# A change to a kernel

A Trainium2 kernel in Tile. Each change is traced through the code before it is run; then its result is given, and at the end why.

## The inputs

From the reference program:

~~~python
kernel_name = 'mk_gnn_preln_d1_gnn_r8_1a2732'
def setup_inputs(seed: int=0):
    np.random.seed(seed)
    _w = jnp.asarray
    def _rec_inputs():
        import jax
        import jax.numpy as jnp
        _gk = jax.random.key(seed)
        x = -0.0001394 + 0.9999 * jax.random.normal(jax.random.fold_in(_gk, 1), (6250, 768), jnp.float32)
        src = jax.random.randint(jax.random.fold_in(_gk, 2), (100000,), 0, 6250, jnp.int32)
        dst = jax.random.randint(jax.random.fold_in(_gk, 3), (100000,), 0, 6250, jnp.int32)
        _o = jnp.argsort(dst, stable=True)
        src = src[_o]
        dst = dst[_o]
        return (x, src, dst)
    x, src, dst = _rec_inputs()
    def _L0_gnn_setup():
        import jax, jax.numpy as jnp
        import numpy as np
        N = 6250
        E = 200000
        IN_DIM = 768
        HID = 256
        OUT_DIM = 768
        HEADS = 4
        NEG_SLOPE = 0.2
        def gat_conv(x, src, dst, W, a_src, a_dst, bias, heads):
            n = x.shape[0]
            h = (x @ W).reshape(n, heads, -1)
            alpha_s = (h * a_src[None]).sum(-1)
            alpha_d = (h * a_dst[None]).sum(-1)
            e = jax.nn.leaky_relu(alpha_s[src] + alpha_d[dst], NEG_SLOPE)
            m = jax.ops.segment_max(e, dst, num_segments=n)
            e = jnp.exp(e - m[dst])
            denom = jax.ops.segment_sum(e, dst, num_segments=n)
            alpha = e / (denom[dst] + 1e-16)
            out = jax.ops.segment_sum(h[src] * alpha[:, :, None], dst, num_segments=n)
            return out.reshape(n, -1) + bias
        key = jax.random.key(seed)
        ks = jax.random.split(key, 12)
        C1 = HID // HEADS
        x = jax.random.normal(ks[0], (N, IN_DIM), dtype=jnp.float32)
        edge_index = jax.random.randint(ks[1], (2, E), 0, N, dtype=jnp.int64)
        sc = lambda f: 1.0 / np.sqrt(f)
        W1 = jax.random.normal(ks[2], (IN_DIM, HEADS * C1), jnp.float32) * sc(IN_DIM)
        a_src1 = jax.random.normal(ks[3], (HEADS, C1), jnp.float32) * sc(C1)
        a_dst1 = jax.random.normal(ks[4], (HEADS, C1), jnp.float32) * sc(C1)
        b1 = jnp.zeros((HEADS * C1,), jnp.float32)
        W2 = jax.random.normal(ks[5], (HID, HID), jnp.float32) * sc(HID)
        a_src2 = jax.random.normal(ks[6], (1, HID), jnp.float32) * sc(HID)
        a_dst2 = jax.random.normal(ks[7], (1, HID), jnp.float32) * sc(HID)
        b2 = jnp.zeros((HID,), jnp.float32)
        Wm1 = jax.random.normal(ks[8], (HID, HID), jnp.float32) * sc(HID)
        bm1 = jnp.zeros((HID,), jnp.float32)
        Wm2 = jax.random.normal(ks[9], (HID, OUT_DIM), jnp.float32) * sc(HID)
        bm2 = jnp.zeros((OUT_DIM,), jnp.float32)
        return {'x': x, 'edge_index': edge_index, 'W1': W1, 'a_src1': a_src1, 'a_dst1': a_dst1, 'b1': b1, 'W2': W2, 'a_src2': a_src2, 'a_dst2': a_dst2, 'b2': b2, 'Wm1': Wm1, 'bm1': bm1, 'Wm2': Wm2, 'bm2': bm2}
    _L0_gnn_all = _L0_gnn_setup()
    _L0_gnn_in = {k: v for k, v in _L0_gnn_all.items() if k in ('W1', 'a_src1', 'a_dst1', 'b1', 'W2', 'a_src2', 'a_dst2', 'b2', 'Wm1', 'bm1', 'Wm2', 'bm2')}
    del _L0_gnn_all
    return {'x': x, 'src': src, 'dst': dst, 'L0_gnn_W1': _L0_gnn_in['W1'], 'L0_gnn_a_src1': _L0_gnn_in['a_src1'], 'L0_gnn_a_dst1': _L0_gnn_in['a_dst1'], 'L0_gnn_b1': _L0_gnn_in['b1'], 'L0_gnn_W2': _L0_gnn_in['W2'], 'L0_gnn_a_src2': _L0_gnn_in['a_src2'], 'L0_gnn_a_dst2': _L0_gnn_in['a_dst2'], 'L0_gnn_b2': _L0_gnn_in['b2'], 'L0_gnn_Wm1': _L0_gnn_in['Wm1'], 'L0_gnn_bm1': _L0_gnn_in['bm1'], 'L0_gnn_Wm2': _L0_gnn_in['Wm2'], 'L0_gnn_bm2': _L0_gnn_in['bm2']}
~~~

## The kernel

This version passes the check below. Parts that the changes do not touch are left out, as marked.

~~~python
from contextlib import ExitStack
from types import SimpleNamespace
import concourse.bass as bass
import concourse.tile as tile
from concourse import mybir
from concourse.bass import ds
from concourse.masks import make_identity
from concourse._compat import with_exitstack
F32 = mybir.dt.float32
BF16 = mybir.dt.bfloat16
I32 = mybir.dt.int32
AF = mybir.ActivationFunctionType
ALU = mybir.AluOpType
AX = mybir.AxisListType
P = 128
# ... lines 16 to 23 left out
NT = -(-N // P)
NQ = 4 * NT
TPG = 4
NG = NQ
# ... lines 28 to 36 left out
TPC = 8
# ... lines 38 to 41 left out
SOON_AT = {2 * g + 1: i for i, g in enumerate(SOON_GROUP)}
# ... lines 43 to 48 left out
NEXT_AT = {2 * g + 1: i for i, g in enumerate(NEXT_GROUP)}
# ... lines 50 to 52 left out
STEPS_AT = {t: [8 * t + 19 + k for k in (1, 2, 5, 8, 11, 14)] for t in range(NT - 2)}
# ... lines 54 to 79 left out
):
# ... lines 81 to 83 left out
    def pool(name, bufs, **kw):
        return ctx.enter_context(tc.tile_pool(name=name, bufs=bufs, **kw))
# ... lines 86 to 88 left out
    ps = edges_stack.enter_context(tc.tile_pool(name="ps", bufs=2, space=bass.MemoryType.PSUM))
# ... lines 90 to 92 left out
    ident = const.tile([P, P], F32, name="ident")
    make_identity(nc, ident)
# ... lines 95 to 109 left out
    both_ps = ps.tile([P, 4 * P], F32, name="iota_ps", bufs=1)
# ... lines 111 to 114 left out
    own_ps = part_ps(4 * P - at_ps[0])
# ... lines 116 to 139 left out
    for layer, H in heads.items():
        table[layer] = dram.tile([NT * P, TW[layer]], F32, name=f"table{layer}")
        sd[layer] = const.tile([P, NT, 2 * H], F32, name=f"sd{layer}")
    def with_scores(ps, wp, W, WT, A, K, H, name):
# ... lines 144 to 146 left out
        scores_in(ps, w, *loaded, K, H)
# ... lines 148 to 154 left out
    def scores_in(ps, w, wt, a, K, H, tag="e", bufs=None):
        nc.vector.tensor_copy(w[:, :, HID:], scores(ps, wt, a, K, H, tag, bufs))
    def scores(ps, wt, a, K, H, tag, bufs):
        p = ps.tile([P, K, 2 * H], F32, name="aps", tag=tag, **({"bufs": bufs} if bufs else {}))
# ... lines 159 to 163 left out
    def in_parts(eng, parts, f, a, b):
        eng.tensor_copy(parts[0], f)
        eng.tensor_sub(a, f, parts[0])
        eng.tensor_copy(parts[1], a)
        eng.tensor_sub(b, a, parts[1])
        eng.tensor_copy(parts[2], b)
# ... lines 170 to 184 left out
    def edge_places(ones):
        dst_i = ones.tile([P, NET], I32, name="dst_i")
        dri = ones.tile([NCH, CH], I32, name="dri")
        for to, of in ((src_i, src_cols), (dst_i, dst_cols), (dri, dst_rows)):
            nc.sync.dma_start(to, of)
            for _ in range(4):
# ... lines 191 to 200 left out
        for _ in range(13):
            yield
        drm = ones.tile([NCH, CH], BF16, name="drm")
        nc.scalar.activation(dst_f, dst_i, AF.Copy)
        yield
        for d, to in ((dst_i, dcol), (dri, drm)):
            nc.vector.tensor_scalar(d, d, PAD_DST | P - 1, None, ALU.bitwise_and)
            yield
            nc.scalar.activation(to, d, AF.Copy)
# ... lines 210 to 219 left out
    gp = edges_stack.enter_context(tc.tile_pool(name="gathered", bufs=AHEAD + 2))
# ... lines 221 to 226 left out
        return gp.tile([P, TPG, max(TW.values())], F32, name="G")[:, :, :TW[layer]]
    def pair_in(layer):
        if half_free[layer]:
            return half_free[layer].pop()
        G = rows_in(layer)
# ... lines 232 to 243 left out
    def soon_places(k):
        step, n = TPG * (SOON_GROUP[2] - SOON_GROUP[0]), len(SOON[k::2])
        assert all(b - a == step // TPG for a, b in zip(SOON_GROUP, SOON_GROUP[2:]))
        first = 2 * soon_pair[k]
        of = src_i[:, first:first + step * n].rearrange("p (n s) -> p n s", s=step)[:, :, :2]
        ok = soon_ok[:, k, :n]
        nc.vector.tensor_tensor(ok, of, soon_end[:, k, :n].unsqueeze(2).to_broadcast([P, n, 2]), ALU.is_lt)
        nc.vector.tensor_tensor(soon_i[:, k, :n], of, ok, ALU.mult)
# ... lines 252 to 259 left out
    def soon_away(held):
        for i in list(soon_G)[:max(len(soon_G) - held, 0)]:
            nc.sync.dma_start(soon_d[i], soon_G.pop(i).rearrange("p t c -> p (t c)"))
# ... lines 263 to 277 left out
    def present(pool, ok):
        d = pool.tile([P, P], F32, name="present", bufs=2)
        nc.scalar.activation(d, ident, AF.Copy, scale=ok)
        return d
    def soon_missing(pool, G, k):
        if 0 <= k < 2 * len(SOON):
            i, t = divmod(k, 2)
            there, hit = SOON[i], soon_hit.pop(k)
            assert not any(T in renewed for T in range(there, NT))
            d = present(pool, soon_ok[:, i % 2, i // 2, t:t + 1])
            soon_p[k] = ps.tile([P, NW[1]], F32, name="missing1", tag="n")
# ... lines 289 to 292 left out
    def soon_whole(G, k):
        if 0 <= k < 2 * len(SOON):
            i, t = divmod(k, 2)
            nc.scalar.activation(G[soon_pair[i] // 2][:, 2 + t, :NW[1]], soon_p.pop(k), AF.Copy)
# ... lines 297 to 301 left out
    def next_places(i):
        of = src_i[:, 2 * next_pair[i]:2 * next_pair[i] + 2]
        nc.vector.tensor_scalar(next_ok[:, i], of, float(NEXT[i] * P), None, ALU.is_lt)
        nc.vector.tensor_tensor(next_i[:, i], of, next_ok[:, i], ALU.mult)
# ... lines 306 to 312 left out
    def next_away():
        for i in range(len(NEXT)):
            nc.sync.dma_start(next_d[i], next_G.pop(i))
# ... lines 316 to 327 left out
    def next_missing(pool, G, i, t):
        there, hit = NEXT[i], next_hit.pop((i, t))
        d = present(pool, next_ok[:, i, t:t + 1])
        next_p[i, t] = ps.tile([P, NW[2]], F32, name="missing2", tag="n")
# ... lines 332 to 335 left out
    def next_whole(G, i, t):
        nc.scalar.activation(G[next_pair[i] // 2][:, 2 + t, :NW[2]], next_p.pop((i, t)), AF.Copy)
    def next_steps(g, pool, G):
        for i, at in enumerate(NEXT_GROUP):
            if g == at - 10:
                next_sources(pool, i)
            for t in range(2):
                first = at - 6 + 4 * t
# ... lines 344 to 350 left out
    with tc.tile_pool(name="w1p", bufs=1) as wp, tc.tile_pool(name="x1", bufs=6) as xp, \
            tc.tile_pool(name="wk1", bufs=3) as wk, tc.tile_pool(name="once", bufs=1) as ones:
        xs, xTs, means, cents, rs = {}, {}, {}, {}, {}
        def fetch_x(i):
            xs[i], _ = load_x(xp, i)
# ... lines 356 to 360 left out
        def moments(i):
            xt = xs[i] if i in TURNED else xs.pop(i)
# ... lines 363 to 372 left out
        def spread_means(i):
            mv, rstd = means[i]
            if i in TURNED:
                c = wk.tile([P, KI, P], F32, name="cent", bufs=2)
                nc.vector.tensor_scalar(c.rearrange("p k n -> p (k n)"), xs.pop(i), mv[:, 0:1], 0.0,
                                        ALU.subtract, ALU.max)
                half = KI // 2
                turned = [ps.tile([P, half, P], F32, name="x_ps", tag=tag, bufs=1)
                          for tag in ("factors", "parts")]
                for k in range(KI):
                    nc.tensor.transpose(turned[k // half][:, k % half], c[:, k], ident)
                means[i] = turned, rstd
                return
            m_ps = ps.tile([P, P], F32, name="mean_ps", tag="n")
            nc.tensor.transpose(m_ps, mv[:, 0:1].to_broadcast([P, P]), ident)
            means[i] = m_ps, rstd
        def centre(i):
            m_ps, rstd = means.pop(i)
            if i in TURNED:
                r = wk.tile([P, KI, P], F32, name="r", bufs=2)
                for k, half in enumerate(m_ps):
                    n = half.shape[1]
                    nc.scalar.activation(r[:, k * n:k * n + n], half, AF.Copy)
# ... lines 396 to 398 left out
            nc.vector.tensor_sub(c, xTs.pop(i), m_ps.unsqueeze(1).to_broadcast([P, KI, P]))
# ... lines 400 to 402 left out
        def features1(i):
            r, rstd = rs.pop(i)
            h_ps = ps.tile([P, HID + 8], F32, name="h_ps", tag="o", bufs=3)
# ... lines 406 to 411 left out
        def keep1(i, h_ps, rstd):
            row = kept[i]
            nc.scalar.activation(heads_row(row)[:, :, :HID // 4],
                                 h_ps[:, :HID].rearrange("p (h c) -> p h c", h=4), AF.Copy, scale=rstd)
            if i >= BARE:
                nc.scalar.activation(sd[1][:, i], h_ps[:, HID:], AF.Copy, scale=rstd)
                powers(row[:, RW[1]:RW[1] + 4], row[:, RW[1] + 4:NW[1]], sd[1][:, i, :4])
        def halve(of, a1b):
            ha = wk.tile([P, 8, HID // 4], F32, name="ha", bufs=2)
            nc.gpsimd.tensor_tensor(ha.rearrange("p (k h) c -> p k h c", k=2),
                                    of.unsqueeze(1).to_broadcast([P, 2, 4, HID // 4]), a1b, ALU.mult)
            for n in (HID // 8, HID // 16):
                hb = wk.tile([P, 8, n], F32, name=f"ha{n}", bufs=2 if n > 16 else 6)
                nc.gpsimd.tensor_tensor(hb, ha[:, :, :n], ha[:, :, n:], ALU.add)
                ha = hb
            return ha
        def scores1(i):
            nc.vector.tensor_reduce(sd[1][:, i], halves.pop(i), AX.X, ALU.add)
# ... lines 430 to 435 left out
        warm_ps = ps.tile([P, 4 * P], F32, name="warm_ps", tag="o", bufs=3)
        def warm(n):
            for _ in range(n):
# ... lines 439 to 451 left out
        def spread_a1():
            p = ps.tile([P, 4 * P], F32, name="a1_ps", tag="o", bufs=3)
            for k in range(4):
                nc.tensor.transpose(p[:, k * P:(k + 1) * P], a1c[:, k:k + 1].to_broadcast([P, P]), ident)
# ... lines 456 to 462 left out
        for i in range(NT):
            h = features1(i)
            if i == 0:
                a1_ps = spread_a1()
                centre(1)
                nc.scalar.activation(a1b.rearrange("p k h c -> p (k h c)"), a1_ps, AF.Copy)
                score_w = [halve(w1[:, k, :HID].rearrange("p (h c) -> p h c", h=4), a1b) for k in range(KI)]
                moments(2)
            elif i == 1:
# ... lines 472 to 491 left out
            if 3 <= i < 3 + KI // 2:
                for k in range(2 * i - 6, 2 * i - 4):
                    nc.vector.tensor_reduce(w1[:, k, HID:], score_w[k], AX.X, ALU.add)
# ... lines 495 to 510 left out
                nc.gpsimd.memset(row[:, NW[1]:], 0.0)
    def prepare(wk, layer, H):
        win = wk.tile([P, NG + 4, 3 * H if layer == 1 else 1], BF16 if layer == 1 else F32, name="win")
        own = wk.tile([P, NT, H], F32, name="own")
        with tc.tile_pool(name=f"prep{layer}", bufs=1) as tmp:
            return prepared(tmp, layer, H, win, own)
    def prepared(wk, layer, H, win, own):
        s, d = sd[layer][:, :, :H], sd[layer][:, :, H:]
        rho = wk.tile([P, NT, H], F32, name="rho")
        nc.scalar.activation(rho, d, AF.Exp, scale=SLOPE - 1.0)
        if layer == 1:
            parts = wk.tile([P, NT, H, 3], BF16, name="parts")
            nc.vector.tensor_copy(parts[:, :, :, 0], rho)
            r1 = wk.tile([P, NT, H], F32, name="r1")
            nc.vector.tensor_sub(r1, rho, parts[:, :, :, 0])
            nc.vector.tensor_copy(parts[:, :, :, 1], r1)
            r2 = wk.tile([P, NT, H], F32, name="r2")
            nc.vector.tensor_sub(r2, r1, parts[:, :, :, 1])
            nc.vector.tensor_copy(parts[:, :, :, 2], r2)
            pv = parts.rearrange("p n h k -> p n (h k)").unsqueeze(2)
        else:
            pv = rho.unsqueeze(2)
        for q in range(4):
            r = slice(32 * q, 32 * q + 32)
            to = win[r, q:q + NG].rearrange("p (n j) k -> p n j k", j=4)
            of = pv[r].to_broadcast([32, NT, 4, win.shape[2]])
            if q % 2:
                nc.scalar.activation(to, of, AF.Copy)
            else:
                nc.vector.tensor_copy(to, of)
        nc.vector.memset(win[64:96, 0:2], 0.0)
        nc.vector.memset(win[96:128, 0:3], 0.0)
        nc.vector.memset(win[0:32, NG:NG + 4], 0.0)
        e1 = wk.tile([P, NT, H], F32, name="e1")
        nc.scalar.activation(e1, s, AF.Exp)
        e2 = wk.tile([P, NT, H], F32, name="e2")
        nc.scalar.activation(e2, s, AF.Exp, scale=SLOPE)
        v = wk.tile([P, NT, H], F32, name="v")
        nc.vector.tensor_mul(v, e2, rho)
        nc.vector.tensor_max(own, v, e1)
        nc.vector.tensor_reduce(flags[:, layer - 1:layer], sd[layer].rearrange("p n k -> p (n k)"),
                                AX.X, ALU.max, apply_absolute_value=True)
        return SimpleNamespace(win=win, own=own)
    drow, mask = {}, {}
    at_end = []
    def rest(n):
        k = 0
        while k < (1 if at_end else n):
            k += 1
            yield 1
    def fetch_rows(r):
        n = min(2, NT - 2 * r) * 16 * P
        if n > 0:
            drow[r] = layer1.rows.tile([P, 32 * P], BF16, name="drow")
            nc.sync.dma_start(drow[r][:, :n], bcast(dmod_d, n, r * 32 * P))
    def layer_edges(layer, H, node, pre, matched, pre_pool):
        C = HID // H
        with tc.tile_pool(name=f"eg{layer}", bufs=6) as eg, \
                tc.tile_pool(name=f"hw{layer}", bufs=4 if layer == 1 else 11) as hwp, \
                tc.tile_pool(name=f"sum{layer}", bufs=4) as sums, \
                tc.tile_pool(name=f"sm{layer}", bufs=4) as sm:
# ... lines 572 to 581 stand in the diff
                          for tag in ("factors", "parts")]
            def tiles(g):
                return range(max(TPG * g, FIRST) - TPG * g, min(TPG * g + TPG, LAST) - TPG * g)
            def gather(g):
                if not 0 <= g < NG:
                    return
                at, back = (SOON_AT, soon_back) if layer == 1 else (NEXT_AT, next_back)
                G[g] = rows_in(layer)
                for t in tiles(g):
                    k = TPG * g + t
                    if k // 2 in at:
                        if t % 2 == 0:
                            back(at[k // 2], G[g][:, t:t + 2])
                        continue
                    n = min(P, LEAD + E - k * P)
                    if n < P:
                        nc.vector.memset(G[g][:, t], 0.0)
                    nc.gpsimd.indirect_dma_start(
                        out=G[g][:n, t], out_offset=None, in_=table[layer],
                        in_offset=bass.IndirectOffsetOnAxis(ap=src_i[:n, k:k + 1], axis=0))
            def both(u):
                return tiles(2 * u)[0], TPG + tiles(2 * u + 1)[-1] + 1
            def make_mask(u):
                if layer == 2 or not 0 <= u < NU:
                    return
                a, b = (t * P for t in both(u))
                mask[u] = layer1.masks.tile([P, 8 * P], BF16, name="mask")
                at = u % 4 * 8 * P
                nc.scalar.activation(mask[u][:, a:b], drow[u // 4][:, at + a:at + b], AF.Abs,
                                     bias=less_p)
                nc.scalar.activation(mask[u][:, a:b], mask[u][:, a:b], AF.Relu, bias=ones_c, scale=-1.0)
            def make_hot(g):
                if not 0 <= g < NG:
                    return
                T = tiles(g)
                k, n = TPG * g + T[0], len(T)
                hot[g] = (eg if layer == 1 else hwp).tile([P, TPG, P], F32, name="hot")
                nc.vector.tensor_tensor(
                    hot[g][:, T[0]:T[0] + n], iota_ps.unsqueeze(1).to_broadcast([P, n, P]),
                    dcol[:, k:k + n].unsqueeze(2).to_broadcast([P, n, P]), ALU.is_equal)
            def ranges(t):
                for u in (2 * t, 2 * t + 1):
                    a, b = both(u)
                    yield u, u % 2 * 8, a, b
            def meet(t):
                if t >= NT:
                    return
                if layer == 2:
                    for u in (2 * t, 2 * t + 1):
# ... lines 631 to 658 stand in the diff
                    return
                n, u = of.stop - of.start, g // 2
                Gg = G[g][:, of]
                if layer == 1:
                    e1, e2 = Gg[:, :, RW[1]:RW[1] + 4], Gg[:, :, RW[1] + 4:NW[1]]
                    at = TPG * (g % 4) + first
                    rho, v, w = (e_ps[g // 4][:, at:at + n, k * H:(k + 1) * H] for k in range(3))
                    nc.vector.tensor_mul(v, e2, rho)
                    nc.vector.tensor_max(w, v, e1)
                    hw = hwp.tile([P, TPG, H, C + 1], F32, name="hw")
                    nc.vector.tensor_mul(
                        hw[:, of], Gg[:, :, :RW[1]].rearrange("p t (h c) -> p t h c", h=H),
                        w.unsqueeze(3).to_broadcast([P, n, H, C + 1]))
                else:
                    row, e1, e2 = rho_ps[u // 2 % 2][:, u % 2], Gg[:, :, HID:HID + 1], Gg[:, :, HID + 2:NW[2]]
                    if one_by_one:
                        for k in range(of.start, of.stop):
                            nc.vector.tensor_scalar(u_ps[:, k % 2], row, e2[:, k - first],
                                                    e1[:, k - first], ALU.mult, ALU.max)
                            nc.vector.tensor_mul(hot[g][:, k], hot[g][:, k], u_ps[:, k % 2])
                    else:
                        for k in range(of.start, of.stop, 2):
                            m = min(2, of.stop - k)
                            a, b = e1[:, k - first:k - first + m], e2[:, k - first:k - first + m]
                            nc.vector.tensor_mul(u_ps[:, :m], row.unsqueeze(1).to_broadcast([P, m, P]),
                                                 b.to_broadcast([P, m, P]))
                            nc.vector.tensor_max(u_ps[:, :m], u_ps[:, :m], a.to_broadcast([P, m, P]))
                            nc.vector.tensor_mul(hot[g][:, k:k + m], hot[g][:, k:k + m], u_ps[:, :m])
                if u not in o_ps:
                    o_ps[u] = ps.tile([P, RW[layer]], F32, name="o_ps", tag="o", bufs=3)
                for k in range(of.start, of.stop):
                    r = (hw[:, k].rearrange("p h c -> p (h c)") if layer == 1 else
                         Gg[:, k - first, :RW[2]])
                    nc.tensor.matmul(o_ps[u], hot[g][:, k], r, start=(g % 2 == 0 and k == 0),
                                     stop=(g % 2 == 1 and k == tiles(g)[-1]))
            def pair(g, p):
                if g >= NG - 3:
                    group(g, 2 * p, 2, g == NG - 1)
                elif p == 1:
                    group(g, 0, TPG)
            done, run, late, begun = {}, {}, [], {}
            def take_sum(u):
                acc = sums.tile([P, RW[layer]], F32, name="acc")
                if u == 0:
                    nc.vector.tensor_copy(acc, o_ps.pop(u))
                else:
                    nc.vector.scalar_tensor_tensor(acc, run[0], keep[:, u % 2:u % 2 + 1],
                                                   o_ps.pop(u), ALU.mult, ALU.add)
                for Q in (2 * u - 1, 2 * u):
                    t, q = divmod(Q, 4)
                    if not 0 <= t < NT - 1:
                        continue
                    if q == 0:
                        done[t] = sums.tile([P, RW[layer]], F32, name="sum", bufs=3)
                    r = slice(32 * q, 32 * q + 32)
                    nc.scalar.activation(done[t][r], acc[r], AF.Copy)
                    if q == 3:
                        late.append(node.steps(t, done.pop(t)))
                        begun[late[-1]] = t
                run[0] = acc
                return acc
            def carry_over(acc):
                nc.vector.memset(acc[96:], 0.0)
                run[0] = node.whole(NT - 1, acc)
            def gather_up(u):
                if u == NU - 1:
                    late.append(node.steps(NT - 1, None, run[0], o_ps.pop(u)))
                    return
                acc = take_sum(u)
                if u == NU - 2:
                    carry_over(acc)
            def advance(g, half=0):
                if layer == 2:
                    for step in list(late):
                        at = STEPS_AT[begun[step]]
                        while at and at[0] <= 2 * g + half:
                            at.pop(0)
                            next(step, 0)
                        if not at:
                            late.remove(step)
                    return
                for _ in range(2 if NG - 4 <= g < NG - 2 else 1):
                    for step in list(late):
                        if next(step, 0) == 0:
                            late.remove(step)
            if layer == 1:
                fetch_rows(0)
# ... lines 746 to 752 stand in the diff
            make_hot(0)
            for g in range(AHEAD):
# ... lines 755 to 766 stand in the diff
                g = h // 2
                if h % 2 == 0:
                    return None
                if g % 2 and 5 <= g < NG - 6:
                    return (g - 5) // 2
                return {NG - 6: NU - 5, NG - 5: NU - 4, NG - 3: NU - 3}.get(g)
            def last_pairs():
                idle_ps = ps.tile([P, 4 * P], F32, name="idle_ps", tag="o", bufs=3)
                def stay_warm(n):
                    for _ in range(n):
                        nc.tensor.matmul(idle_ps, idle[:, :P], idle, start=True, stop=True)
                acc = take_sum(NU - 2)
                before, = late
                stay_warm(8)
                pair(NG - 2, 0)
                next(before)
                carry_over(acc)
                next(before)
                stay_warm(2)
                next(before)
                pair(NG - 2, 1)
                next(before)
                pair(NG - 1, 0)
                pair(NG - 1, 1)
                next(before)
                last = node.steps(NT - 1, None, run[0], o_ps.pop(NU - 1))
                for of in (last, last, before, last, before, before, last):
                    next(of, 0)
                late.clear()
            hot_at, made = {}, 1
            for g in range(NG):
                lead = 1 + (max(0, min(6, (g - NG + 25) // 3)) if layer == 2 else g >= NG - 4)
                hot_at[g] = range(made, min(NG, g + 1 + lead))
                made = hot_at[g].stop
            for g in range(NG):
                t, j = divmod(g, 4)
                if layer == 2 and g >= NG - 2:
                    if g == NG - 2:
                        last_pairs()
                    continue
                if g == NG - 2:
                    at_end.append(g)
                while gathered < min(NG, g + 1 + min(AHEAD, max(4, SHORT - g), max(2, SHORT + 19 - g))):
                    gather(gathered)
                    gathered += 1
                pair(g, 0)
                if g == NG - 1:
                    pair(g, 1)
                if g == NG - 2:
                    gather_up(NU - 2)
                advance(g)
                if taken_up(2 * g) is not None:
                    gather_up(taken_up(2 * g))
                for h in hot_at.get(g, ()):
# ... lines 821 to 841 stand in the diff
                            if g == hits_at + 3 + (k % 2 == 0):
                                soon_whole(G, k)
                            if g == hits_at:
                                soon_hits(pre_pool, k)
                            if g == hits_at + 1 + (k % 2 == 0):
                                soon_missing(pre_pool, G, k)
                        if g == at - 13:
                            soon_sources(pre_pool, i)
                else:
                    next_steps(g, pre_pool, G)
                if layer == 1 and 100 <= g < 100 + len(NEXT):
                    next_places(g - 100)
                if g < NG - 1:
                    pair(g, 1)
# ... lines 856 to 865 stand in the diff
            if layer == 1:
                gather_up(NU - 1)
                advance(NG)
            while late:
                advance(NG)
            at_end.clear()
    def turn(o, p):
        for j in range(KH):
            nc.tensor.transpose(p[:, j], o[:, j * P:(j + 1) * P], ident)
    def straighten(wk, layer, p):
        rT = wk.tile([P, KH, P], F32, name="rT")
        for j in range(KH):
            nc.scalar.activation(rT[:, j], p[:, j], AF.Relu, bias=bT[layer][:, j:j + 1])
        return rT
    with tc.tile_pool(name="w2p", bufs=1) as wp, tc.tile_pool(name="wk2", bufs=2) as wk:
        soon_away(SOON_HELD // 2)
        w2 = wp.tile([P, KH, HID + 2], F32, name="w2")
        nc.sync.dma_start(w2[:, :, :HID], W2.rearrange("(k p) f -> p k f", p=P))
        w2_in = weights_in(wp, W2T, A2, KH, 1, "w2")
        class Node1:
            own = []
            def prefetch(self, t):
# ... lines 888 to 902 stand in the diff
                nc.vector.tensor_mul(mine, heads_row(kept[t]),
                                     self.own[t].unsqueeze(2).to_broadcast([P, 4, n]))
                all_ = wk.tile([P, 4, n], F32, name="all_")
                nc.vector.tensor_add(all_, mine, sum_.rearrange("p (h c) -> p h c", h=4))
                return all_
            def steps(self, t, sum_, most=None, last=None):
                C = HID // 4
                if most is None:
                    if not at_end:
                        yield from rest(10 if t < NT - 5 else 2)
                    all_ = self.whole(t, sum_)
                else:
                    all_ = wk.tile([P, 4, C + 1], F32, name="all_")
                    nc.vector.tensor_add(all_, most, last.rearrange("p (h c) -> p h c", h=4))
                rden = rden_ps[:, t % 2 * 4:t % 2 * 4 + 4]
                nc.vector.reciprocal(rden, all_[:, :, C])
                o = wk.tile([P, HID], F32, name="o")
                nc.vector.tensor_mul(o.rearrange("p (h c) -> p h c", h=4), all_[:, :, :C],
                                     rden.unsqueeze(2).to_broadcast([P, 4, C]))
                p = ps.tile([P, KH, P], F32, name="tp", tag="n")
                turn(o, p)
                yield from rest(4)
                rT = straighten(wk, 1, p)
                h_ps = ps.tile([P, HID + 2], F32, name="h_ps", tag="n")
                for k in range(KH):
                    nc.tensor.matmul(h_ps, rT[:, k], w2[:, k], start=(k == 0), stop=(k == KH - 1))
                yield from rest(4)
                renewed.add(t)
                row = kept[t][:, :TW[2]]
                nc.scalar.activation(row[:, :HID], h_ps[:, :HID], AF.Copy)
                powers(row[:, HID:HID + 1], row[:, HID + 2:NW[2]], h_ps[:, HID:HID + 1])
                nc.vector.memset(row[:, HID + 1:HID + 2], 1.0)
                nc.sync.dma_start(table[2][t * P:(t + 1) * P], row)
                nc.scalar.activation(sd[2][:, t], h_ps[:, HID:], AF.Copy)
        with tc.tile_pool(name="rows", bufs=2) as layer1.rows, \
                tc.tile_pool(name="masks", bufs=6) as layer1.masks, tc.tile_pool(name="pre1", bufs=1) as pre:
            pre1 = prepare(pre, 1, 4)
            layer_edges(1, 4, Node1(), pre1,
                        lambda: scores_in(ps, w2, *w2_in, KH, 1, "parts", 1), pre)
    with tc.tile_pool(name="wmp", bufs=1) as wp, tc.tile_pool(name="x3", bufs=3) as xp, \
            tc.tile_pool(name="wk3", bufs=2) as wk, tc.tile_pool(name="pre2", bufs=1) as pre:
        wm1 = wp.tile([P, KH, HID], F32, name="wm1")
        wm2 = wp.tile([P, KH, OUT_DIM], F32, name="wm2")
        bm1c = wp.tile([P, KH], F32, name="bm1c")
        bm2r = wp.tile([3, OUT_DIM], BF16, name="bm2r")
        ones_r = wp.tile([3, P], BF16, name="ones_r")
        half = OUT_DIM // 2
        pre2 = SimpleNamespace()
        bad_i = const.tile([1, 1], I32, name="bad_i")
        def matched():
            vars(pre2).update(vars(prepare(pre, 2, 1)))
            nc.scalar.dma_start(wm1, Wm1.rearrange("(k p) f -> p k f", p=P))
            nc.scalar.dma_start(wm2, Wm2.rearrange("(k p) f -> p k f", p=P))
            with nc.allow_non_contiguous_dma(reason="256 numbers"):
                nc.scalar.dma_start(bm1c, bm1.rearrange("(k p) -> p k", p=P))
            nc.scalar.dma_start(bm2r, bm2_d)
            nc.vector.memset(ones_r, 1.0)
        def hold(ok):
            bad = ok.tile([P, 4], F32, name="bad")
            rel, far = (ok.tile([P, NET], F32, name=name) for name in ("rel", "far"))
            nc.vector.tensor_sub(rel, dst_f, wbase.rearrange("p g t -> p (g t)"))
            nc.vector.tensor_reduce(flags[:, 2:3], rel, AX.X, ALU.min)
            nc.vector.tensor_scalar(far, dst_f, float(N), -float(PAD_DST), ALU.is_ge, ALU.mult)
            nc.vector.tensor_add(far, rel, far)
            nc.vector.tensor_reduce(flags[:, 3:4], far, AX.X, ALU.max)
# ... lines 968 to 970 left out
            n_ps = ps.tile([1, 4], F32, name="n_ps", tag="n")
            nc.tensor.matmul(n_ps, ones_c, bad, start=True, stop=True)
            n_sb = ok.tile([1, 1], F32, name="n_sb")
            nc.vector.tensor_reduce(n_sb, n_ps, AX.X, ALU.add)
            nc.vector.tensor_scalar(bad_i, n_sb, 1.0, None, ALU.min)
        def start_y(s, y_ps=None, last=False):
            if y_ps is None and last:
                y_ps = ps.tile([P, half], F32, name="y_ps", tag="o", bufs=3)
            elif y_ps is None:
                y_ps = ps.tile([P, half], F32, name="y_ps", tag="n")
            nc.tensor.matmul(y_ps, ones_r, bm2r[:, s * half:(s + 1) * half], start=True, stop=False)
            return y_ps
        class Node2:
# ... lines 984 to 995 left out
            def prefetch(self, t):
                if t % 2 and t < NT - 1:
                    self.fetch(t - 1)
                if t == 3:
                    with tc.tile_pool(name="ok", bufs=1) as ok:
# ... lines 1001 to 1006 left out
            def whole(self, t, sum_):
                all_ = wk.tile([P, RW[2]], F32, name="all_")
                if t == NT - 1:
                    nc.vector.scalar_tensor_tensor(all_, kept[t][:, :RW[2]], pre2.own[:, t], sum_,
                                                   ALU.mult, ALU.add)
                else:
                    mine = mine_ps[:, :RW[2]]
                    nc.vector.tensor_scalar(mine, kept[t][:, :RW[2]], pre2.own[:, t], None, ALU.mult)
                    nc.vector.tensor_add(all_, mine, sum_)
                return all_
            def steps(self, t, sum_, most=None, last=None):
# ... lines 1018 to 1027 left out
                nc.scalar.activation(o, all_[:, :HID], AF.Copy, scale=rden)
                p, m_ps = ps.tile([P, 2, KH, P], F32, name="tp", tag="n").rearrange("p s k n -> s p k n")
# ... lines 1030 to 1042 left out
                xt, n = self.xs.pop(t)
# ... lines 1044 to 1074 left out
        layer_edges(2, 1, Node2(), pre2, matched, pre)
# ... lines 1076 to 1078 left out
def general(ctx, tc, v):
    nc = tc.nc
    KH = HID // P
    const, dram, bcast, ident, sd, table = (
        v[k] for k in ("const", "dram", "bcast", "ident", "sd", "table"))
    NTP = NT + 1
    RWG = 4 * (HID // 4 + 1)
    with ExitStack() as own:
        def pool(name, bufs, **kw):
            return own.enter_context(tc.tile_pool(name=name, bufs=bufs, **kw))
        keepp = pool("gen", 1)
        sm = pool("gsm", 1)
        wk = pool("gwk", 1)
        ps = pool("gps", 2, space=bass.MemoryType.PSUM)
# ... lines 1093 to 1104 left out
        with tc.tile_pool(name="gonce", bufs=1) as ones:
# ... lines 1106 to 1110 left out
            nc.vector.tensor_reduce(ends[:NCH, 0:1], drf, AX.X, ALU.min)
# ... lines 1112 to 1115 left out
            nc.vector.tensor_reduce(ends[:NCH, 1:2], real, AX.X, ALU.max)
# ... lines 1117 to 1130 left out
        with nc.allow_non_contiguous_dma(reason="four numbers a node"):
# ... lines 1132 to 1139 left out
        def chunk(layer, H, c, b):
            C = HID // H
            idx = sm.tile([P, TPC], I32, name="idx")
            nc.sync.dma_start(idx, v["src_cols"][:, ds(c * TPC, TPC)])
            di = sm.tile([P, TPC], I32, name="di")
            nc.sync.dma_start(di, v["dst_cols"][:, ds(c * TPC, TPC)])
            df = sm.tile([P, TPC], F32, name="df")
            nc.vector.tensor_copy(df, di)
            TWl = v["TW"][layer]
            G = wk.tile([P, TPC, TWl], F32, name="G", tag="G")
# ... lines 1150 to 1153 left out
            if layer == 1:
                sc = sm.tile([P, TPC, 4], F32, name="sc")
# ... lines 1156 to 1161 left out
            s_in = sm.tile([P, H, TPC], F32, name="s_in")
            nc.scalar.activation(s_in, sc.rearrange("p t h -> p h t"), AF.Copy)
            s_ps = ps.tile([P, P], F32, name="s_ps", tag="tp")
            nc.tensor.transpose(s_ps[:H * TPC], s_in.rearrange("p h t -> p (h t)"), ident)
            s_sb = sm.tile([H * TPC, P], F32, name="s_sb")
            nc.scalar.activation(s_sb, s_ps[:H * TPC], AF.Copy)
            s_d = gdram.tile([H * TPC, P], F32, name="s_d", tag=f"s_d{layer}")
            nc.sync.dma_start(s_d, s_sb)
            drow = wk.tile([P, CH], F32, name="drow", tag="drow")
            nc.scalar.dma_start(drow, bcast(dstf_d[ds(c, 1)], CH))
            base = sm.tile([P, 1], F32, name="base")
            nc.vector.tensor_copy(base, first[:, ds(b, 1)])
            nid = sm.tile([P, 2], F32, name="nid")
            nc.vector.tensor_scalar(nid, pidx, base, None, ALU.add)
            drel = sm.tile([P, TPC], F32, name="drel")
# ... lines 1177 to 1185 left out
            top = sm.tile([P, 2, H], F32, name="top")
            junk = wk.tile([P, CH], F32, name="junk", tag="junk")
            for h in range(H):
                S = wk.tile([P, CH], F32, name="S", tag="S")
                nc.sync.dma_start(S, bcast(s_d, CH, h * CH))
                for w in range(2):
                    nc.vector.tensor_tensor_reduce(
                        out=junk, in0=pen[:, w], in1=S, scale=1.0, scalar=-BIG,
                        op0=ALU.add, op1=ALU.max, accum_out=top[:, w, h:h + 1])
            was = sm.tile([P, 2, 2, H], F32, name="was")
            nc.vector.tensor_copy(was, st[:, ds(b, 2), :, :H])
            new = sm.tile([P, 2, H], F32, name="new")
            nc.vector.tensor_max(new, was[:, :, 0], top)
            both = sm.tile([P, 2, 2, H], F32, name="both")
            nc.vector.tensor_add(both[:, :, 0], was[:, :, 0], was[:, :, 1])
            nc.vector.tensor_add(both[:, :, 1], new, was[:, :, 1])
            m = sm.tile([P, 2, 3, H], F32, name="m")
# ... lines 1203 to 1207 left out
            fall = sm.tile([P, 2, H], F32, name="fall")
            nc.vector.tensor_sub(fall, m[:, :, 0], m[:, :, 1])
            fade = sm.tile([P, 2, H], F32, name="fade")
            nc.scalar.activation(fade, fall, AF.Exp)
            e_ps = ps.tile([P, TPC, 2, H], F32, name="e_ps", tag="mm")
            for t in range(TPC):
                for w in range(2):
                    nc.tensor.matmul(e_ps[:, t], mask[:, w, t * P:(t + 1) * P], m[:, w, 1:3],
                                     start=(w == 0), stop=(w == 1))
            z = sm.tile([P, TPC, H], F32, name="z")
            nc.vector.tensor_add(z, sc, e_ps[:, :, 1])
            l = sm.tile([P, TPC, H], F32, name="l")
            nc.vector.scalar_tensor_tensor(l, z, SLOPE, z, ALU.mult, ALU.max)
            d = sm.tile([P, TPC, H], F32, name="d")
            nc.vector.tensor_sub(d, l, e_ps[:, :, 0])
            dn = sm.tile([P, TPC, H], F32, name="dn")
            nc.vector.tensor_scalar(dn, d, 0.0, None, ALU.min)
            wt = sm.tile([P, TPC, H], F32, name="wt")
# ... lines 1226 to 1231 left out
            nc.scalar.activation(hw[:, :, :, C], wt, AF.Copy)
# ... lines 1233 to 1238 left out
            for w in range(2):
                o_ps = ps.tile([P, RWG], F32, name="o_ps", tag="o")
# ... lines 1241 to 1252 left out
        def turned(layer, H, i):
            C = HID // H
            av = acc[:, ds(i, 1), :H * (C + 1)].rearrange("p t (h c) -> p (t h) c", h=H)
            den = sm.tile([P, H], F32, name="den")
            nc.vector.tensor_scalar(den, av[:, :, C], 1e-16, None, ALU.add)
            rden = sm.tile([P, H], F32, name="rden")
# ... lines 1259 to 1262 left out
            p = ps.tile([P, KH, P], F32, name="tp", tag="tp")
            for j in range(KH):
                nc.tensor.transpose(p[:, j], o[:, j * P:(j + 1) * P], ident)
# ... lines 1266 to 1271 left out
        w2 = v["with_scores"](ps, keepp, v["W2"], v["W2T"], v["A2"], KH, 1, "gw2")
        with tc.For_i(0, NT) as i:
            rT = turned(1, 4, i)
            h_ps = ps.tile([P, HID + 2], F32, name="h_ps", tag="mm")
# ... lines 1276 to 1278 left out
            nc.scalar.activation(row[:, :HID + 1], h_ps[:, :HID + 1], AF.Copy)
            nc.vector.memset(row[:, HID + 1:], 1.0)
            nc.sync.dma_start(table[2][ds(i * P, P)], row)
            nc.scalar.activation(sd[2][:, ds(i, 1)], h_ps[:, HID:].unsqueeze(1), AF.Copy)
# ... lines 1283 to 1294 left out
        def finish(i, first, n):
# ... lines 1296 to 1299 left out
            m_ps = ps.tile([P, KH, P], F32, name="m_ps", tag="mm")
# ... lines 1301 to 1308 left out
            for s in range(2):
                y_ps = ps.tile([P, half], F32, name="y_ps", tag="e")
# ... lines 1311 to 1317 left out
        finish(NT - 1, slice((NT - 1) * P, N), N - (NT - 1) * P)
def kernel(**inputs):
# ... lines 1320 to 1326 left out
    def by_head(*vectors):
        H, C = vectors[0].shape
# ... lines 1329 to 1353 left out
    args = [nc.dram_tensor(name, a.shape, mybir.dt.from_np(a.dtype), kind="ExternalInput").ap()
# ... lines 1355 to 1360 left out
~~~

## The check

Each version is built for the chip and then run in the instruction-level simulator with its race detector on. The run must end, and the outputs must be finite and agree with the reference within bounds. A version can fail by a data race, a semaphore race, a deadlock, NaN or inf, wrong values, a read of memory that it has not written, or a refusal by the build. The simulator fills memory that was never written with NaN and refuses most reads of bytes that still belong to an earlier tile. Tile gives a tile its slot at its first write; tiles of one tag take their slots in the order in which the code first writes them, while other ready work may be reordered; a deadlock over slots is found when the kernel is built. The race detector takes semaphore waits and drains, with what follows from them, as order. Queue order serves between TensorE's matmuls and transposes, except in the row-tile case below; on another engine it does not order a compute instruction's write after an earlier compute instruction's read, whatever the distance. It also counts as data races, when nothing orders them, two engines on one PSUM bank and 32-partition quadrant, reads included; two matmuls from different row tiles of one tiling mode into one bank and quadrant; and two Pool instructions in which different Q7 cores both read or both write the same 16 partitions, the cores being counted from each operand's start partition. A wait on an engine's compute instruction covers its earlier compute instructions. Most reads of SBUF or PSUM bytes last written under another tensor's name are refused, padding included.

## Change 1, to the kernel above

~~~diff
--- before.py
+++ after.py
@@ -572,10 +572,14 @@
             G, hot, e_ps, o_ps = {}, {}, {}, {}
             parts = {}
             if layer == 1:
-                bank = ps.tile([P, 4 * P], F32, name="factors", tag="factors", bufs=1)
-                factors, rest_ps = bank[:, :2 * 16 * 3 * H], bank[:, 2 * 16 * 3 * H:]
-                factors = factors.rearrange("p (s t k) -> p s t k", s=2, t=16)
-                node.keep_own(pre.own, rest_ps)
+                node.keep_own(pre.own)
+                add_up = sm.tile([P, 4 * H], BF16, name="add_up", bufs=1)
+                nc.vector.memset(add_up, 0.0)
+                for j in range(4):
+                    r = slice(32 * j, 32 * j + 32)
+                    nc.vector.tensor_reduce(
+                        add_up[r, j * H:(j + 1) * H],
+                        ident[r, 32 * j:32 * j + 3 * H].rearrange("p (h k) -> p h k", k=3), AX.X, ALU.max)
             else:
                 u_ps = mine_ps[:, :2 * P].rearrange("p (t n) -> p t n", t=2)
                 rho_ps = [ps.tile([P, 2, P], F32, name="rho_ps", tag=tag, bufs=1)
@@ -631,28 +635,29 @@
                         nc.tensor.transpose(rho_ps[t % 2][:, u % 2],
                                             pre.win[:, 2 * u + 2].to_broadcast([P, P]), ident)
                     return
-                parts[t] = ps.tile([P, 16, 3 * H], F32, name="e_parts", tag="parts", bufs=1)
                 for u, at, a, b in ranges(t):
                     m = mask.pop(u)
-                    for k in range(a, b):
-                        nc.tensor.matmul(parts[t][:, at + k], m[:, k * P:(k + 1) * P],
-                                         pre.win[:, 2 * u + 2], start=True, stop=True)
-            def met(t):
-                (_, _, a, _), (_, at, _, b) = ranges(t)
-                return slice(a, at + b)
-            def parts_out(t):
-                if t >= NT:
-                    return
-                to = sm.tile([P, 16, 3 * H], F32, name="parts_sb", bufs=3)
-                nc.scalar.activation(to[:, met(t)], parts[t][:, met(t)], AF.Copy)
-                parts[t] = to
+                    for k in range(a, b, 4):
+                        q, n = (at + k) // 4, (min(k + 4, b) - k) * P
+                        nc.tensor.matmul(lanes[32 * q:32 * q + 3 * H, :n], pre.win[:, 2 * u + 2],
+                                         m[:, k * P:k * P + n], start=True, stop=True,
+                                         tile_position=(0, 32 * q))
+            def lanes_out(t):
+                if t < NT:
+                    parts[t] = sm.tile([P, 4 * P], BF16, name="lanes_sb", bufs=2)
+                    nc.scalar.activation(parts[t], lanes, AF.Copy)
+            def spread(t):
+                if t < NT:
+                    of = parts.pop(t)
+                    parts[t] = ps.tile([P, 4, 4 * H], F32, name="e_parts", tag="factors", bufs=1)
+                    for c in range(4):
+                        nc.tensor.matmul(parts[t][:, c], of[:, c * P:(c + 1) * P], add_up, start=True, stop=True)
             def join(t):
                 if layer == 2 or t >= NT:
                     return
-                e_ps[t] = factors[:, t % 2]
-                nc.vector.tensor_reduce(
-                    e_ps[t][:, met(t), :H],
-                    parts.pop(t)[:, met(t)].rearrange("p t (h k) -> p t h k", k=3), AX.X, ALU.add)
+                e_ps[t] = sm.tile([P, 16, 3 * H], F32, name="factors", bufs=3)
+                nc.scalar.activation(e_ps[t].rearrange("p (j c) k -> p c j k", c=4)[:, :, :, :H],
+                                     parts.pop(t).rearrange("p c (j h) -> p c j h", h=H), AF.Copy)
             def group(g, first, n, one_by_one=False):
                 of = slice(first, min(first + n, tiles(g)[-1] + 1))
                 if of.start >= of.stop:
@@ -746,7 +751,7 @@
                 soon_away(0)
                 fetch_rows(1)
                 soon_sources(pre_pool, 0)
-                for u in range(4):
+                for u in range(6):
                     make_mask(u)
             else:
                 next_away()
@@ -755,12 +760,18 @@
                 gather(g)
             gathered = AHEAD
             matched()
+            if layer == 1:
+                lanes = ps.tile([P, 4 * P], F32, name="lanes", tag="parts", bufs=1)
+                nc.vector.memset(lanes, 0.0)
             meet(0)
             if layer == 2:
                 meet(1)
-            if layer == 1:
-                parts_out(0)
-            join(0)
+            else:
+                lanes_out(0)
+                spread(0)
+                join(0)
+                meet(1)
+                lanes_out(1)
             def taken_up(h):
                 if layer == 2:
                     return UP_AT.get(h)
@@ -821,21 +832,28 @@
                     make_hot(h)
                 if j == 0:
                     if layer == 1 and t % 2 == 0:
-                        fetch_rows(t // 2 + 2)
+                        fetch_rows(t // 2 + 3 if t > 0 else 2)
                     node.prefetch(t)
                     if layer == 1:
-                        meet(t + 2 if t > 0 else 1)
+                        spread(t + 2 if t > 0 else 1)
+                        meet(t + 3 if t > 0 else 2)
                 elif j == (2 if t < NT - 1 else 1):
                     node.ahead(t)
-                elif j % 2 and (layer == 2 or t > 0):
-                    make_mask((g + (11 if layer == 1 else 7)) // 2)
+                elif j % 2 and layer == 1 and t > 0:
+                    make_mask((g + 15) // 2)
                 if layer == 1 and t == 0:
-                    for u in ((), (4, 5), (6,), (7,))[j]:
+                    for u in ((6, 7), (), (8,), (9,))[j]:
                         make_mask(u)
                     if j == 1:
-                        parts_out(1)
+                        fetch_rows(3)
+                        join(1)
+                        lanes_out(2)
                     if j == 2:
-                        meet(2)
+                        spread(2)
+                        meet(3)
+                if layer == 1 and t > 0:
+                    if j == 2:
+                        lanes_out(t + 3)
                 if layer == 1:
                     for i, at in enumerate(SOON_GROUP):
                         for k, hits_at in ((2 * i, at - (8 if at <= SHORT else 6)), (2 * i + 1, at - (5 if at <= SHORT else 4))):
@@ -856,10 +874,10 @@
                 if layer == 2 and j == 3:
                     meet(t + 2)
                 advance(g, 1)
-                if j == 3:
-                    if layer == 1:
-                        parts_out(t + 2)
-                    join(t + 1)
+                if j == 3 and layer == 1:
+                    if t == 0:
+                        lanes_out(3)
+                    join(t + 2)
                 if taken_up(2 * g + 1) is not None:
                     gather_up(taken_up(2 * g + 1))
                 hot.pop(g, None)
@@ -888,15 +906,11 @@
                 pass
             def ahead(self, t):
                 pass
-            def keep_own(self, own, rest_ps):
-                n = 0
-                for to in (own_ps, rest_ps):
-                    m = min(NT - n, to.shape[1] // 4)
-                    to = to[:, :4 * m].rearrange("p (n h) -> p n h", h=4)
-                    nc.vector.tensor_copy(to, own[:, n:n + m])
-                    self.own.extend(to[:, k] for k in range(m))
-                    n += m
-                assert n == NT
+            def keep_own(self, own):
+                n = own_ps.shape[1] // 4
+                to = own_ps[:, :4 * n].rearrange("p (n h) -> p n h", h=4)
+                nc.vector.tensor_copy(to, own[:, :n])
+                self.own.extend((to if k < n else own)[:, k] for k in range(NT))
             def whole(self, t, sum_):
                 n = HID // 4 + 1
                 mine = mine_ps.rearrange("p (h c) -> p h c", h=4)
~~~

### Trace

1. The diff in order.
   - Setup: the `factors` PSUM bank goes; `keep_own` loses `rest_ps`; a bf16 `add_up` [128, 16] appears in `sm`.
   - `meet`: matmuls now write 32-partition lanes of one `lanes` bank. `lanes_out` copies to a bf16 `lanes_sb` (2 slots), `spread` writes `e_parts` (tag `factors`, 1 slot), and `join` copies to an SBUF `factors` (3 slots).
   - Prologue: six masks instead of four; `lanes` is made and zeroed (tag `parts`).
   - Loop: new indices for `fetch_rows`, `make_mask`, `meet`, `lanes_out`, `spread` and `join`.
   - `keep_own`: the tail is served straight from `own`.

2. `add_up`. The tile is zeroed, then for each j rows 32j..32j+31 reduce `ident[r, 32*j:32*j+12]` as (h k) by max. Row 32j+i gets 1 in column 4j+h for 3h <= i < 3h+3; rows 12..31 of the quadrant get 0. `parts` in `prepared` flattens as (h k), so the order agrees. The output is bf16 from a max of zeros and ones, which accumulates nothing; how widely the builder's low-precision check reaches is not printed, which leaves a small risk.

3. Does the lane layout hold where the first tile is not 0? `q = (at + k) // 4`, with columns always starting at 0, needs `a` to be a multiple of 4. FIRST's definition is left out. The unchanged `group(0, 0, 4)` takes `of = slice(0, ...)` and multiplies `hot[g][:, 0]`, and the accumulation starts only at `k == 0`. `gather` and `make_hot` write only from `tiles(g)[0]`, so a passing kernel has `a` = 0. Thus u=0 gives k=0,4 and q=0,1; u=1 (at=8) gives q=2,3. All 512 columns of all lanes are written at t=0.

4. The end: E=100000 is about 782 tiles of 784, so the last `b` may be about 6. For k=4 then n=256 and q=3. The remaining columns of that lane keep the previous t's finite values, and `group` reads only real tiles. Mask columns read stay within `a:b`.

5. Operand legality in `meet`: lhsT is `pre.win[:, 2u+2]` [128, 12] bf16, rhs at most [128, 512] bf16, output 12 partitions from 32q, 512 fp32, exactly one 2 KiB bank. Column tile 32q matches the output's start partition, as the Trainium skill's TensorE page requires. Do the four lanes conflict in one bank? Every one has row position 0 and K=128, so they are different column tiles of one row tile; the PSUM page allows those at once in disjoint partitions.

6. Rows 12..31 of each quadrant: who writes them before `lanes_out` reads all 128? `nc.vector.memset(lanes, 0.0)` does, under the same name. By the PSUM page, `first_mm` clears bits, not data, and a 12-row matmul leaves the inactive partitions' data alone. Every matmul has `start=True`, so no set bit leads to an addition. Zeros persist for all t.

7. Is bf16 in `lanes_sb` a loss? The mask is relu(1 - |drow - p|) over integers, so each column has at most one 1 and a lane element is a single bf16 part, hi, mid or lo. Rounding it to bf16 changes nothing. `spread` then contracts: `of[:, c*P:(c+1)*P]` as lhsT, `add_up` as rhs, giving hi+mid+lo in fp32 at [edge, c, 4j+h]. The precision of the old reduce is kept.

8. `join`: the output view "p (j c) k -> p c j k" sends (c, j, h) to tile 4j+c, matching `meet`, where lane q chunk c is tile 4q+c. Both views are [128, 4, 4, 4]. `group` reads only columns :H before writing v and w. Nothing unwritten is read.

9. Order of `lanes` and `parts`. Prologue: meet 0, out 0, spread 0, join 0, meet 1, out 1. At t=0: j0 spread 1, meet 2; j1 join 1, out 2; j2 spread 2, meet 3; j3 out 3, join 2. At t=1: j0 spread 3, meet 4; j2 out 4; j3 join 3. At t=46: spread 48, meet 49 returns, out 49 skipped, join 48. Each `meet` follows the previous copy out and each `spread` the previous `join`, so one slot of each suffices; Tile supplies the waits between PE, ACT and DVE. `lanes_sb` never holds more than two unread.

10. SBUF `factors`: join t+2 comes after `pair(4t+3, 1)`, the last reader of t, so at most t (its reads already issued), t+1 and t+2 hold slots, and there are three. join(3) reuses slot 0 only after t=1's last pair, long after t=0's reads were issued. Readers of t=1 begin at g=4, after join 1 at g=1.

11. Masks, six slots: 0..5 up front. meet 0, 1 and 2 pop all six before 6 and 7 are made. 8 comes at g=2, 9 at g=3, and meet 4 at g=4 needs 8 and 9. At g=5, (5+15)//2=10; at g=7, 11; meet 5 at g=8 needs them. In general 2t+8 and 2t+9 meet the next trip. The last are 96 and 97, made at t=44 and used at t=45.

12. `drow`, two slots: 0 and 1 serve masks 0..7. `fetch_rows(2)` at g=0 reuses slot 0 after masks 0..3; `fetch_rows(3)` at g=1 follows masks 6 and 7. At t=2, fetch 4 replaces row 2, whose masks 8..11 are all made. At t=42, fetch 24 precedes mask 96; at t=44, r=25 gives n<0 and is skipped. No circular wait arises.

13. Tags: `matched()` uses `parts` for `aps`, released after its copy to w2; `lanes` is first written next. Layer 2's `rho_ps` takes `factors` and `parts` after the final join and copy. PSUM stays at 1+1+1+3+2 = 8 banks. SBUF grows by about 2 KiB of `lanes_sb` plus a small `add_up`, `factors` replacing `parts_sb` at 768 bytes by three; the total cannot be formed.

14. `keep_own`: n must not exceed 49. The layout lines 111 to 114 are left out, though the printed lines show own_ps as the remainder of a bank and the old code needing a second area to reach 49. For k>=n, `own[:, k]` is [128, 4] in SBUF, written by `tensor_max` in `prepared` and alive with pool `pre1`. `whole` accepts it unchanged.

15. Layer 2: its `join` calls only returned, and `make_mask` returned; `meet(t + 2)` at j==3 stays. Nothing is lost there.

16. No fault was found. The riskiest new access is the full-bank read in `lanes_out`, closed by the memset of `lanes` and by `first_mm` leaving data alone. Residual risk lies in builder checks, SBUF space and left-out constants. The forecast is a pass.

Verdict before the run: it passes the check (chance of passing: 80 in 100).

### Result

The version passed the check. It also gave the right result on a Trainium2 chip.

## Why change 1 passed

A near version deadlocked:

~~~text
DeadlockException: Deadlock detected!
Tile aps_2323 (needed by I-2324, InstMatmult from kernel.py::161) is waiting for a slot of tag 'parts' of pool 'ps' (bufs=1); all of that tag's slots are held by lanes_2177.
Tile G_2418 (needed by I-2421, InstDMACopy from kernel.py::605) is waiting for a slot of tag 'G' (without tag= or offset=, a tile's tag is its name) of pool 'gathered' (bufs=10); all of that tag's slots are held by G_2219, G_2232, G_2245, G_2258, G_2271, G_2284, G_2297, G_2310, G_2348, G_2391.
[cut]
~~~

From that version to this one:

~~~diff
--- before.py
+++ after.py
@@ -574,6 +574,4 @@
             if layer == 1:
                 node.keep_own(pre.own)
-                lanes = ps.tile([P, 4 * P], F32, name="lanes", tag="parts", bufs=1)
-                nc.vector.memset(lanes, 0.0)
                 add_up = sm.tile([P, 4 * H], BF16, name="add_up", bufs=1)
                 nc.vector.memset(add_up, 0.0)
@@ -763,4 +761,7 @@
             gathered = AHEAD
             matched()
+            if layer == 1:
+                lanes = ps.tile([P, 4 * P], F32, name="lanes", tag="parts", bufs=1)
+                nc.vector.memset(lanes, 0.0)
             meet(0)
             if layer == 2:
@@ -832,5 +833,5 @@
                 if j == 0:
                     if layer == 1 and t % 2 == 0:
-                        fetch_rows(t // 2 + 3)
+                        fetch_rows(t // 2 + 3 if t > 0 else 2)
                     node.prefetch(t)
                     if layer == 1:
@@ -844,7 +845,6 @@
                     for u in ((6, 7), (), (8,), (9,))[j]:
                         make_mask(u)
-                    if j == 0:
-                        fetch_rows(2)
                     if j == 1:
+                        fetch_rows(3)
                         join(1)
                         lanes_out(2)
~~~

The weak place is the one slot of tag `parts`. `lanes` keeps it for all of layer 1, because every later `meet` and `lanes_out` uses it. The callback run by `matched()`, `scores_in(ps, w2, *w2_in, KH, 1, "parts", 1)`, takes the same slot for `aps`. This version creates and zeroes `lanes` after `matched()`, so `aps` is written first and released by the `tensor_copy` into `w2`.

The near version zeroed `lanes` in the setup. Its message says so directly: `aps_2323`, needed by the matmul I-2324, waits on `parts`, "held by lanes_2177".

Why `lanes` could not finish first can only be inferred, since the message is cut. The `gathered` pool has `AHEAD + 2` slots, ten here, so the eight held `G` tiles numbered below `aps_2323` are those of the prologue's `gather(0)` to `gather(7)`, the other two come from the loop's first turns, and `G_2418` is the next. Not even group 0 had released its rows, so the block lies before any sum or `node.steps`. Group 0 needs `join(0)`, which needs `meet(0)`, whose matmuls the code writes after I-2324; likely TensorE's work stood behind I-2324, so `lanes` could not reach its last read. The rule, that a slot goes at first write and in code order within a tag, comes from the check's text.

In the new order the memset also precedes `meet(0)`, so each `lanes_out` reads written rows. The PSUM page says `first_mm` clears bits and not data.

The trace in hindsight. The forecast was right. Step 13 decided it: "released after its copy to w2; `lanes` is first written next" is the order that the near version broke. Step 16 ranked the full-bank read as the riskiest access instead, though step 6 closes that read as well.

The recount of the masks (96 and 97 made at t=44), the rows (r=25 gives n below 0), the schedule to t=46 and the eight PSUM banks agrees with the code.

Step 3 inferred FIRST, step 4 assumed where the last tile falls, and step 14 judged the size of `own_ps` from printed lines, its layout lines being left out. The result settles these for this run, together with the bf16 reduce doubt of step 2 and the SBUF total of step 13.

To carry over. When a change makes a tile live through a whole loop on a tag with one slot, find every other tile of that tag and check that its first write and last read come before the long-lived tile's first write in code order, or wholly after its last read, as layer 2's `rho_ps` does here.
